# A change to a kernel

A Trainium2 kernel in raw Bass. Each change is traced through the code before it is run; then its result is given, and at the end why.

## The inputs

From the reference program:

~~~python
kernel_name = 'mk_gnn_resnorm_d1_gnn_r8_75daa1'
_drawn_inputs = setup_inputs
def setup_inputs(seed: int=0):
    np.random.seed(seed)
    _w = jnp.asarray
    def _rec_inputs():
        import jax
        import jax.numpy as jnp
        _gk = jax.random.key(seed)
        x = -6.415e-05 + 1 * jax.random.normal(jax.random.fold_in(_gk, 1), (6250, 512), jnp.float32)
        src = jax.random.randint(jax.random.fold_in(_gk, 2), (100000,), 0, 6250, jnp.int32)
        dst = jax.random.randint(jax.random.fold_in(_gk, 3), (100000,), 0, 6250, jnp.int32)
        _o = jnp.argsort(dst, stable=True)
        src = src[_o]
        dst = dst[_o]
        return (x, src, dst)
    x, src, dst = _rec_inputs()
    def _L0_gnn_setup():
        import jax, jax.numpy as jnp
        import numpy as np
        N, E, DM, H, DFF = (2500, 80000, 512, 8, 256)
        DK = DM // H
        def _layernorm(x, g, b, eps=1e-05):
            mu = jnp.mean(x, axis=-1, keepdims=True)
            var = jnp.mean(jnp.square(x - mu), axis=-1, keepdims=True)
            return (x - mu) * jax.lax.rsqrt(var + eps) * g + b
        key = jax.random.key(seed)
        ks = jax.random.split(key, 12)
        s = 0.02
        h = jax.random.normal(ks[0], (N, DM), dtype=jnp.float32)
        src = jax.random.randint(ks[1], (E,), 0, N, dtype=jnp.int32)
        dst = jnp.sort(jax.random.randint(ks[2], (E,), 0, N, dtype=jnp.int32))
        return {'h': h, 'src': src, 'dst': dst, 'Wq': jax.random.normal(ks[3], (DM, DM), dtype=jnp.float32) * s, 'Wk': jax.random.normal(ks[4], (DM, DM), dtype=jnp.float32) * s, 'Wv': jax.random.normal(ks[5], (DM, DM), dtype=jnp.float32) * s, 'Wo': jax.random.normal(ks[6], (DM, DM), dtype=jnp.float32) * s, 'ln1_g': jnp.ones((DM,), jnp.float32), 'ln1_b': jnp.zeros((DM,), jnp.float32), 'ln2_g': jnp.ones((DM,), jnp.float32), 'ln2_b': jnp.zeros((DM,), jnp.float32), 'W1': jax.random.normal(ks[7], (DM, DFF), dtype=jnp.float32) * s, 'b1': jnp.zeros((DFF,), jnp.float32), 'W2': jax.random.normal(ks[8], (DFF, DM), dtype=jnp.float32) * s, 'b2': jnp.zeros((DM,), jnp.float32)}
    _L0_gnn_all = _L0_gnn_setup()
    _L0_gnn_in = {k: v for k, v in _L0_gnn_all.items() if k in ('Wq', 'Wk', 'Wv', 'Wo', 'ln1_g', 'ln1_b', 'ln2_g', 'ln2_b', 'W1', 'b1', 'W2', 'b2')}
    del _L0_gnn_all
    return {'x': x, 'src': src, 'dst': dst, 'L0_gnn_Wq': _L0_gnn_in['Wq'], 'L0_gnn_Wk': _L0_gnn_in['Wk'], 'L0_gnn_Wv': _L0_gnn_in['Wv'], 'L0_gnn_Wo': _L0_gnn_in['Wo'], 'L0_gnn_ln1_g': _L0_gnn_in['ln1_g'], 'L0_gnn_ln1_b': _L0_gnn_in['ln1_b'], 'L0_gnn_ln2_g': _L0_gnn_in['ln2_g'], 'L0_gnn_ln2_b': _L0_gnn_in['ln2_b'], 'L0_gnn_W1': _L0_gnn_in['W1'], 'L0_gnn_b1': _L0_gnn_in['b1'], 'L0_gnn_W2': _L0_gnn_in['W2'], 'L0_gnn_b2': _L0_gnn_in['b2']}
def setup_inputs(seed=0):
    import zlib
    import numpy as np
    out = dict(_drawn_inputs(seed))
    spreads = {'L0_gnn_ln1_g': (1.0, 0.2),
     'L0_gnn_ln1_b': (0.0, 0.1),
     'L0_gnn_ln2_g': (1.0, 0.2),
     'L0_gnn_ln2_b': (0.0, 0.1),
     'L0_gnn_b1': (0.0, 0.752),
     'L0_gnn_b2': (0.0, 0.1)}
    factors = {'L0_gnn_Wq': 8.0, 'L0_gnn_Wk': 8.0}
    for name, (base, spread) in spreads.items():
        noise = np.random.default_rng([zlib.crc32(name.encode()), seed]).standard_normal(out[name].shape)
        drawn = base * np.exp(spread * noise) if base else spread * noise
        out[name] = jnp.asarray(drawn.astype(out[name].dtype))
    for name, factor in factors.items():
        out[name] = (out[name] * factor).astype(out[name].dtype)
    return out
~~~

## The kernel

This version passes the check below. Parts that the changes do not touch are left out, as marked.

~~~python
import concourse.bass as bass
from concourse import mybir
from contextlib import ExitStack
P = 128
NODES, EDGES, D, HEADS, DFF = 6250, 100000, 512, 8, 256
DK = D // HEADS
KC = D // P
FC = DFF // P
BLOCKS = -(-NODES // P)
TILES = 784
STEPS = 832
UN = 16
RUNS = 16
RL = STEPS // RUNS
RE = RL * P
GROUPS = 7
TROWS = GROUPS * P
XT = 53
W = D + HEADS
RING = 8
# ... lines 21 to 28 stand in the diff
    ds = bass.ds
    ctx = ExitStack()
    def sb(name, shape, dt=f32):
        return ctx.enter_context(nc.sbuf_tensor(name, shape, dt))
    def sem(name):
        return ctx.enter_context(nc.semaphore(name))
    def wait(eng, s, n):
        if not isinstance(n, int) or n > 0:
            eng.wait_ge(s, n)
            if eng is nc.gpsimd and not isinstance(n, int):
                eng.nop(nofuse=True)
    def repeat(eng, n, body, start=0):
        body(start)
        with eng.Fori(start + 1, n) as i:
            body(i)
    def load8(eng, regs, table, at):
        eng.load(regs, table[0:1, ds(at, 8)])
        return [eng.snap(r, min_val=0, max_val=BLOCKS - 1) for r in regs]
    def wait(eng, s, n):
        if not isinstance(n, int) or n > 0:
            eng.wait_ge(s, n)
            if eng is nc.gpsimd and not isinstance(n, int):
                eng.nop(nofuse=True)
    def repeat(eng, n, body, start=0):
        body(start)
        with eng.Fori(start + 1, n) as i:
            body(i)
    def load8(eng, regs, table, at):
        eng.load(regs, table[0:1, ds(at, 8)])
        return [eng.snap(r, min_val=0, max_val=BLOCKS - 1) for r in regs]
    def dram(name, shape, dt):
# ... lines 60 to 66 stand in the diff
    with ctx:
        R = sb("R", [P, BLOCKS * W])
        E = sb("E", [P, (RL + 1) * P])
        wq = sb("wq", [P, KC, D])
        wv = sb("wv", [P, KC, D])
        w1 = sb("w1", [P, KC, DFF])
        w2 = sb("w2", [P, FC, D])
        ring = sb("ring", [P, RING, D])
        prod = sb("prod", [P, 4, D])
        oh = sb("oh", [P, 2, 8, P])
        loc = sb("loc", [P, 2, 8 * P], bf16)
# ... lines 78 to 89 stand in the diff
        g1_col = sb("g1_col", [P, KC])
        o1_col = sb("o1_col", [P, KC])
        eps = sb("eps", [P, 1])
        est = sb("est", [P, HEADS, UN])
        junk = sb("junk", [P, DK])
        q_blk = R[:, :].rearrange("p (b w) -> p b w", w=W)
        wk = ring[:, 0:KC, :]
        e_all = E[:, 0:HEADS * STEPS].rearrange("p (h s) -> p h s", h=HEADS)
# ... lines 98 to 105 left out
        s_tT, s_tTc = sem("table_transposed"), sem("table_copied")
        s_rows, s_tst, s_tld = sem("table_rows_ready"), sem("table_rows_stored"), sem("block_rows_in")
        s_dc = sem("vector_chain")
        chain = [0]
        def link(dve, ins):
            chain[0] += 1
            ins.then_inc(s_dc, 1)
            dve.wait_ge(s_dc, chain[0])
        TB = 34 * W
        N3 = GROUPS * P
        def tmp(n, cols=N3):
            return R[:, TB + n * N3:TB + n * N3 + cols]
        last_i, lastf, key = (E[:, i * TILES:(i + 1) * TILES] for i in range(3))
        rows_i = tmp(0, 3 * N3).bitcast(i32).rearrange("p (g w) -> p g w", g=GROUPS)
        dstf = tmp(3).rearrange("p (g w) -> p g w", g=GROUPS)
# ... lines 121 to 127 stand in the diff
        iota_t = E[:, 4 * TILES:5 * TILES]
        iota_ti = E[:, 5 * TILES:6 * TILES].bitcast(i32)
# ... lines 130 to 132 left out
        x_tile = lambda t: a["xt"][ds(t, 1)].rearrange("a p k n -> p (a k) n")
        kout = prod[:, 0:2, :]
# ... lines 135 to 141 stand in the diff
                sp.dma_start(wq[:], a["wq"]).then_inc(s_w, 16)
                def load(t, slot):
                    wait(sp, s_kps, t - 1)
                    sp.dma_start(xt[:, slot], x_tile(t)).then_inc(s_x[slot], 16)
                def store(t, slot):
                    wait(sp, s_kout, t + 1)
                    sp.dma_start(k_tab[ds(t * P, P), :], kout[:, slot]).then_inc(s_kst[slot], 16)
                def pair(i):
                    for slot in range(2):
# ... lines 151 to 154 left out
                        if isinstance(t, int) and t == 1:
                            sp.dma_start(wv[:], a["wv"]).then_inc(s_w2, 16)
                            sp.dma_start(w1[:], a["w1"]).then_inc(s_w2, 16)
                            sp.dma_start(w2[:], a["w2"]).then_inc(s_w2, 16)
                        if not (isinstance(t, int) and t == 0):
                            store(t - 1, 1 - slot)
                pair(0)
# ... lines 162 to 172 stand in the diff
                with sp.Fori(8, BLOCKS // 2) as i:
                    pair(i)
# ... lines 175 to 196 left out
                def pair(i):
                    tile(i, 0)
                    tile(i, 1)
# ... lines 200 to 212 left out
            def _(act):
# ... lines 214 to 221 left out
                def pair(i):
                    tile(i, 0)
                    tile(i, 1)
                pair(0)
# ... lines 226 to 232 stand in the diff
            @block.gpsimd
            def _(pool):
                nc.gpsimd.memset(ident[:], 0.0).then_inc(s_pc, 1)
# ... lines 236 to 252 left out
            def _(dve):
# ... lines 254 to 276 left out
                for g in range(GROUPS):
                    ins = v.tensor_scalar(dstf[:, g, :], dstf[:, g, :], base[:, g:g + 1], None, ALU.subtract)
# ... lines 279 to 306 stand in the diff
                load_loc(sp, 1, 1)
                sp.dma_start(xt[:, 0], x_tile(0)).then_inc(s_xv, 16)
                def body(i):
                    for half in range(2):
                        n = 2 * i + 2 + half
                        wait(sp, s_oh, n - 1)
                        load_loc(sp, n, half)
                    wait(sp, s_vout, i + 1)
                    sp.dma_start(v_tab[ds(i * P, P), :], vout[:]).then_inc(s_vst, 16)
                    wait(sp, s_vst, 16 * (i + 1))
                    sp.dma_start(xt[:, 0], x_tile(i + 1)).then_inc(s_xv, 16)
# ... lines 318 to 324 left out
                def body(i):
                    for half in range(2):
                        s = UN * i + 8 * half
                        wait(pool, s_mul, s - 7)
                        nc.gpsimd.tensor_copy(idx[:, half, :], src_t[:, ds(s, 8)]).then_inc(s_idx, 1)
                        wait(pool, s_idx, 2 * i + half + 1)
                        for u in range(8):
                            wait(pool, s_mul, s + u - 7)
                            pool.indirect_dma_start(out=ring[:, u, :], out_offset=None, in_=k_tab,
                                                    in_offset=bass.IndirectOffsetOnAxis(ap=idx[:, half, u:u + 1], axis=0),
                                                    bounds_check=bound, oob_is_err=False).then_inc(s_k[u], 16)
# ... lines 336 to 359 left out
            def _(dve):
# ... lines 361 to 366 left out
                def body(i):
                    for u in range(UN):
# ... lines 369 to 374 left out
                        wait(dve, s_k[u % 8], 32 * i + 16 * (u // 8 + 1))
# ... lines 376 to 440 stand in the diff
                sp.dma_start(wq[:], a["wo"]).then_inc(s_wo, 16)
                for name, to in zip(("ln1_g", "ln1_b", "ln2_g", "ln2_b", "b2"), gains):
                    sp.dma_start(to, a[name].to_broadcast([P, D])).then_inc(s_wo, 16)
# ... lines 444 to 477 stand in the diff
                        ins = nc.tensor.matmul(ps_b[:, j:j + 1], w1[:, c, j * P:(j + 1) * P], o1_col[:, c:c + 1],
                                               start=(c == 0), stop=(c == KC - 1))
                ins.then_inc(s_bp, 1)
                for way in range(2):
                    pe.wait_ge(s_col, way + 1)
                    for n in range(2):
                        ins = nc.tensor.transpose(ps_c[0:1, 0, n * P:(n + 1) * P], cols[:, 2 * way + n:2 * way + n + 1], ident[:])
                    ins.then_inc(s_colT, 1)
                    pe.wait_ge(s_row, way + 1)
                    nc.tensor.matmul(ps_c[:, 1, 0:1], rows[0:1, 4 * way + 3, :], one[0:1, 0:1],
# ... lines 488 to 519 stand in the diff
                    v.tensor_copy(got, ps_c[0:1, 0, 0:P])
# ... lines 521 to 527 left out
                    else:
                        link(dve, v.tensor_tensor_scan(inc[:, ::-1], res[:, ::-1], got[:, ::-1], -BIG, ALU.add, ALU.max))
                        v.tensor_copy(heads(carry)[:, :, 0:RUNS - 1], heads(inc)[:, :, 1:RUNS]).then_inc(s_row, 1)
                    dve.wait_ge(s_rowT, way + 1)
                    link(dve, v.tensor_copy(cols[:, 4 + way:5 + way], ps_c[:, 1, 0:1]))
# ... lines 533 to 571 stand in the diff
                def weights(c, slot):
                    wait(act, s_exT, c - 1)
                    nc.scalar.activation(exs[:, slot, :], E[:, ds(c * P, P)], ACT.Exp, scale=DK ** -0.5).then_inc(s_exp, 1)
# ... lines 575 to 580 left out
                def body(i):
                    for par in range(2):
                        c = 2 * i + par
                        for j in range(UN):
                            s = UN * c + j
                            if j == 6:
                                weights(c + 1, 1 - par)
                            if j == 12:
                                copies(c + 1, 1 - par)
                            if j == 0:
# ... lines 591 to 597 stand in the diff
                            ins.then_inc(s_wa, 1)
                repeat(act, RL // 2, body)
            @block.tensor
            def _(pe):
# ... lines 602 to 607 left out
                def body(i):
                    for par in range(2):
                        c = 2 * i + par
                        for j in range(UN):
# ... lines 612 to 622 left out
                            nc.tensor.matmul(ps_a[:, j % 2, D:W], oht[:, j % 4, :],
                                             exl[:, par, :].rearrange("p (h j) -> p h j", h=HEADS)[:, :, j],
                                             start=True, stop=True).then_inc(s_pv, 1)
                repeat(pe, RL // 2, body)
            @block.vector
# ... lines 628 to 644 stand in the diff
                        v.tensor_copy(locr[:, par, :], loc_c[:, ds(c, 1), :].rearrange("p c j -> p (c j)")).then_inc(s_loc3, 1)
                        wait(dve, s_loc3, c + 1)
                        for j in range(UN):
                            s = UN * c + j
                            wait(dve, s_pv, s - 3)
                            v.tensor_scalar(oht[:, j % 4, :], iota_row[:], locr[:, par, j:j + 1], None,
# ... lines 651 to 666 stand in the diff
        names = ("rz", "an", "aT", "aTc", "o", "t1", "mv1", "sd1", "rs1", "n1", "x1b", "xT", "xTc",
                 "h", "hr", "f", "t2", "mv2", "sd2", "rs2", "n2", "y", "mv3", "sd3", "fin")
        (f_rz, f_an, f_aT, f_aTc, f_o, f_t1, f_mv1, f_sd1, f_rs1, f_n1, f_x1b, f_xT, f_xTc,
         f_h, f_hr, f_f, f_t2, f_mv2, f_sd2, f_rs2, f_n2, f_y, f_mv3, f_sd3, f_fin) = (sem("finish_" + n) for n in names)
        f_z, f_g1, f_g2, f_o2, f_nm3 = (sem("finish_" + n) for n in ("z", "g1", "g2", "o2", "nm3"))
# ... lines 672 to 675 left out
        an, aT, x1, x1T, x1b, t2 = (pairs(k) for k in range(6))
        xa, xb, outb = ([ring[:, 2 * k + n, :] for n in range(2)] for k in range(3))
        hT = [oh[:, 0, 2 * n:2 * n + 2, :].rearrange("p a w -> p (a w)") for n in range(2)]
        g1, ob, g2, o2, _ = gains
        wo = wq
# ... lines 681 to 687 stand in the diff
            def run(eng, period):
                for k in range(-1, 4):
                    period(k, k % 2)
# ... lines 691 to 697 stand in the diff
                def period(k, slot):
                    t = k + 1
                    if in_range(t):
                        p = 1 - slot
                        wait(sp, f_t1, t - 1)
                        sp.dma_start(xa[p], a["x"][ds(t * P, P), :]).then_inc(s_xa[p], 16)
                    t = k - 1
                    if in_range(t):
# ... lines 706 to 714 stand in the diff
                run(sp, period)
                store(BLOCKS - 1, 0, NODES - (BLOCKS - 1) * P)
                sp.wait_ge(s_st[0], 16 * (BLOCKS // 2 + 1))
                sp.wait_ge(s_st[1], 16 * (BLOCKS // 2))
            @block.tensor
# ... lines 720 to 762 left out
            def _(act):
                def root(s, src, done, n):
                    wait(act, src, n)
                    nc.scalar.activation(s[:, 8:9], s[:, 7:8], ACT.Sqrt, bias=eps[:]).then_inc(done, 1)
# ... lines 767 to 774 left out
                def period(k, slot):
                    t, p = k - 1, 1 - slot
                    if in_range(t):
                        wait(act, f_xT, t + 1)
                        wait(act, f_h, 2 * t - 2)
                        nc.scalar.activation(x1T[p], ps_xT[:], ACT.Copy).then_inc(f_xTc, 1)
# ... lines 781 to 786 stand in the diff
                    if in_range(k):
# ... lines 788 to 793 left out
                    if in_range(t):
# ... lines 795 to 811 stand in the diff
                        wait(pool, s_xb[p], 8 * (t - p) + 16)
                        nc.gpsimd.tensor_tensor(t2[p], t2[p], xb[p], ALU.add).then_inc(f_y, 1)
# ... lines 814 to 822 left out
            def _(dve):
                v = nc.vector
                def stats(ln, p, x, ready, n, done):
                    s = stat[ln][p]
                    wait(dve, ready, n)
                    v.bn_stats(s[:, 0:6], x).then_inc(f_bs[ln], 1)
                    wait(dve, f_bs[ln], n)
                    dve.nop(nofuse=True)
                    v.bn_aggr(s[:, 6:8], s[:, 0:6]).then_inc(done, 1)
                def scales(ln, p, ready, n, done):
                    s = stat[ln][p]
                    wait(dve, ready, n)
                    v.reciprocal(s[:, 9:10], s[:, 8:9]).then_inc(f_rc[ln], 1)
                    wait(dve, f_rc[ln], n)
                    v.tensor_scalar(s[:, 10:11], s[:, 6:7], s[:, 9:10], -1.0, ALU.mult, ALU.mult).then_inc(done, 1)
                def period(k, slot):
                    t, p = k - 2, slot
# ... lines 840 to 846 stand in the diff
                        z = q_blk[:, ds(t, 1), D:W].rearrange("p a w -> p (a w)")
                        wait(dve, f_an, t - 1)
# ... lines 849 to 862 stand in the diff
                        wait(dve, s_xa[p], 8 * (t - p) + 16)
                        wait(dve, f_g1, t - 1)
# ... lines 865 to 878 stand in the diff
    import concourse.bacc as bacc
# ... lines 880 to 911 left out
~~~

## The check

Each version is built for the chip and then run in the instruction-level simulator with its race detector on. The run must end, and the outputs must be finite and agree with the reference within bounds. A version can fail by a data race, a semaphore race, a deadlock, NaN or inf, wrong values, a read of memory that it has not written, or a refusal by the build. The simulator fills memory that was never written with NaN and refuses most reads of bytes that still belong to an earlier tile.

## Change 1, to the kernel above

~~~diff
--- before.py
+++ after.py
@@ -21,8 +21,8 @@
 SKIP = 20000
 BIG = 2.0 ** 126
 EPS = 1e-5
-SUM_HEADS = (4, 5)
-MUL_HEADS = (4, 4)
+SUM_HEADS = 4
+MUL_HEADS = 4
 def program(nc, a, out):
     f32, bf16, i32 = mybir.dt.float32, mybir.dt.bfloat16, mybir.dt.int32
     ALU, ACT, AX = mybir.AluOpType, mybir.ActivationFunctionType, mybir.AxisListType
@@ -60,7 +60,6 @@
         return nc.dram_tensor(name, shape, dt, kind="Internal").ap()
     k_tab = dram("k_tab", (BLOCKS * P, D), f32)
     v_tab = dram("v_tab", (RL * P, D), f32)
-    inv_d = dram("inv_d", (TROWS * P,), bf16)
     seg_d = dram("seg_d", (TROWS * P,), bf16)
     loc_d = dram("loc_d", (TROWS * P,), bf16)
     blk_d = dram("blk_d", (TROWS,), i32)
@@ -78,12 +77,13 @@
         xt = sb("xt", [P, 2, KC, P])
         vout = sb("vout", [P, D])
         src_t = sb("src_t", [P, TROWS], i32)
-        loc_t = sb("loc_t", [P, TROWS])
+        loc_t = sb("loc_t", [P, TROWS], bf16)
+        inv_t = sb("inv_t", [P, TROWS], bf16)
         blk1 = sb("blk1", [1, STEPS], i32)
         blk3 = sb("blk3", [1, STEPS], i32)
         idx = sb("idx", [P, 2, 8], i32)
         ident = sb("ident", [P, P])
-        iota_row = sb("iota_row", [P, P])
+        iota_row = sb("iota_row", [P, P], bf16)
         iota_col = sb("iota_col", [P, 1])
         one = sb("one", [1, 1])
         b1_col = sb("b1_col", [P, FC])
@@ -121,7 +121,7 @@
         prevf = tmp(4).rearrange("p (g w) -> p g w", g=GROUPS)
         srcf = tmp(5).rearrange("p (g w) -> p g w", g=GROUPS)
         valid = tmp(6).rearrange("p (g w) -> p g w", g=GROUPS)
-        packed = tmp(7, 3 * N3 // 2).bitcast(bf16).rearrange("p (k g w) -> p k g w", k=3, g=GROUPS)
+        packed = tmp(7, N3).bitcast(bf16).rearrange("p (k g w) -> p k g w", k=2, g=GROUPS)
         small = E[:, 3 * TILES:3 * TILES + 64]
         scol, tstep, bstep, base = (small[:, i * 8:i * 8 + GROUPS] for i in range(4))
         scol_i, tstep_i, bstep_i = (small[:, 32 + i * 8:32 + i * 8 + GROUPS].bitcast(i32) for i in range(3))
@@ -135,7 +135,7 @@
         x_tile = lambda t: a["xt"][ds(t, 1)].rearrange("a p k n -> p (a k) n")
         with nc.psum_tensor("ps_q", [P, 2, D], f32) as ps_q, \
                 nc.psum_tensor("ps_k", [P, 2, D], f32) as ps_k, \
-                nc.psum_tensor("ps_t", [P, 2, D], f32) as ps_t, nc.Block() as block:
+                nc.psum_tensor("ps_t", [P, 2, D], f32) as ps_t, nc.Block(no_gpsimd_drain=True) as block:
             @block.sync
             def _(sp):
                 sp.dma_start(last_i.bitcast(i32), a["tile_last"][0:1, :].to_broadcast([P, TILES])).then_inc(s_tin, 16)
@@ -162,11 +162,11 @@
                 with sp.Fori(1, 8) as i:
                     pair(i)
                 sp.wait_ge(s_rows, 1)
-                for n, t in enumerate((inv_d, seg_d, loc_d)):
+                for n, t in enumerate((seg_d, loc_d)):
                     sp.dma_start(t.rearrange("(g p w) -> p g w", p=P, w=P), packed[:, n]).then_inc(s_tst, 16)
                 with nc.allow_non_contiguous_dma(reason="896 block numbers, once"):
                     sp.dma_start(blk_d.rearrange("(g p) -> p g", p=P), bstep_i).then_inc(s_tst, 16)
-                    sp.wait_ge(s_tst, 64)
+                    sp.wait_ge(s_tst, 48)
                     sp.dma_start(blk1[:], blk_d[0:STEPS].rearrange("(a s) -> a s", a=1)).then_inc(s_tld, 16)
                     sp.dma_start(blk3[:].rearrange("a (c j) -> a c j", j=RUNS),
                                  blk_d[0:STEPS].rearrange("(a j c) -> a c j", a=1, j=RUNS)).then_inc(s_tld, 16)
@@ -226,7 +226,7 @@
                 with act.Fori(1, 12) as i:
                     pair(i)
                 act.wait_ge(s_tTc, 2 * GROUPS)
-                act.wait_ge(s_tst, 64)
+                act.wait_ge(s_tst, 48)
                 with act.Fori(12, BLOCKS // 2) as i:
                     pair(i)
                 tile(BLOCKS // 2, 0)
@@ -279,28 +279,29 @@
                 link(dve, ins)
                 link(dve, v.tensor_scalar(valid, dstf, 0.0, None, ALU.is_ge))
                 link(dve, v.scalar_tensor_tensor(valid, dstf, float(P - 1), valid, ALU.is_le, ALU.mult))
-                v.tensor_scalar(packed[:, 0], valid, 1.0, BIG, ALU.subtract, ALU.mult)
-                v.scalar_tensor_tensor(packed[:, 1], prevf, -BIG, valid, ALU.mult, ALU.mult)
+                v.scalar_tensor_tensor(packed[:, 0], prevf, -BIG, valid, ALU.mult, ALU.mult)
                 link(dve, v.scalar_tensor_tensor(dstf, dstf, -255.0, valid, ALU.add, ALU.mult))
                 link(dve, v.tensor_scalar_add(dstf, dstf, 255.0))
-                link(dve, v.tensor_copy(packed[:, 2], dstf))
+                link(dve, v.tensor_copy(packed[:, 1], dstf))
                 link(dve, v.tensor_scalar(valid, valid, -float(SKIP), float(SKIP), ALU.mult, ALU.add))
                 v.tensor_tensor(srcf, srcf, valid, ALU.add).then_inc(s_rows, 1)
                 for g in range(GROUPS):
                     for n, to in ((0, src_t), (1, loc_t)):
                         dve.wait_ge(s_tT, 2 * g + n + 1)
                         v.tensor_copy(to[:, g * P:(g + 1) * P], ps_t[:, n, 0:P]).then_inc(s_tTc, 1)
+                dve.wait_ge(s_tTc, 2 * GROUPS)
+                link(dve, v.tensor_scalar(inv_t[:], loc_t[:], float(P), -BIG, ALU.is_ge, ALU.mult))
         s_idx = sem("index_columns_ready")
         s_k = [sem(f"k_rows_in{i}") for i in range(RING)]
         s_loc = [sem(f"loc_in{i}") for i in range(2)]
         s_oh, s_qx, s_mul, s_sum = sem("onehot_ready"), sem("q_expanded"), sem("product_ready"), sem("scalar_heads_summed")
         s_red, s_xv, s_vps, s_vout, s_vst = (sem(n) for n in ("vector_heads_summed", "xt_for_v_in", "v_product_done", "v_copied", "v_stored"))
-        s_mc, s_ac = sem("vector_scores_moved"), sem("scalar_scores_moved")
+        s_mc = sem("scores_moved")
         def load_loc(sp, n, half):
             sp.dma_start(loc[:, half], loc_d[ds(n * 8 * P, 8 * P)].rearrange("(a w) -> a w", a=1)
                          .to_broadcast([P, 8 * P])).then_inc(s_loc[half], 16)
         with nc.psum_tensor("ps_qx", [P, 4, D], f32) as ps_qx, \
-                nc.psum_tensor("ps_v", [P, D], f32) as ps_v, nc.Block() as block:
+                nc.psum_tensor("ps_v", [P, D], f32) as ps_v, nc.Block(no_gpsimd_drain=True) as block:
             @block.sync
             def _(sp):
                 load_loc(sp, 0, 0)
@@ -376,65 +377,89 @@
                         wait(dve, s_sum, s - 3)
                         nc.vector.tensor_tensor(prod[:, u % 4, :], ps_qx[:, u % 4, :], ring[:, u % 8, :],
                                                 ALU.mult).then_inc(s_mul, 1)
-                        if u:
-                            sums(s - 1, u - 1)
-                    sums(UN * i + UN - 1, UN - 1)
-                    wait(dve, s_red, UN * i + UN)
-                    lo, hi = SUM_HEADS
-                    nc.vector.tensor_copy(e_all[:, 0:lo, ds(UN * i, UN)], est[:, 0:lo, :])
-                    nc.vector.tensor_copy(e_all[:, lo:hi, ds(UN * i, UN)].rearrange("p h (u two) -> p h u two", two=2)[:, :, :, 1],
-                                          est[:, lo:hi, 1::2]).then_inc(s_mc, 1)
-                    wait(dve, s_mc, i + 1)
+                        if not (isinstance(s, int) and s == 0):
+                            sums(s - 1, (u - 1) % UN)
+                        if u == 10:
+                            move(2 * i, 0)
+                        if u == 2 and not isinstance(i, int):
+                            move(2 * i - 1, 1)
                 def sums(s, u):
                     wait(dve, s_mul, s + 1)
-                    n = SUM_HEADS[u % 2]
-                    nc.vector.tensor_reduce(est[:, 0:n, u], prod[:, u % 4, 0:n * DK]
-                                            .rearrange("p (h d) -> p h d", h=n), AX.X, ALU.add).then_inc(s_red, 1)
+                    nc.vector.tensor_reduce(est[:, 0:SUM_HEADS, u], prod[:, u % 4, 0:SUM_HEADS * DK]
+                                            .rearrange("p (h d) -> p h d", h=SUM_HEADS), AX.X, ALU.add).then_inc(s_red, 1)
+                def move(n, half):
+                    wait(dve, s_red, 8 * n + 8)
+                    wait(dve, s_sum, 8 * n + 8)
+                    nc.vector.tensor_tensor(e_all[:, :, ds(8 * n, 8)], est[:, :, 8 * half:8 * half + 8],
+                                            inv_t[:, ds(8 * n, 8)].unsqueeze(1).to_broadcast([P, HEADS, 8]),
+                                            ALU.add).then_inc(s_mc, 1)
                 repeat(dve, RL, body)
+                sums(STEPS - 1, UN - 1)
+                move(2 * RL - 1, 1)
             @block.scalar
             def _(act):
                 def body(i):
                     for u in range(UN):
                         s = UN * i + u
                         wait(act, s_mul, s + 1)
-                        for h in range(SUM_HEADS[u % 2], HEADS):
+                        wait(act, s_mc, 2 * i - 1 + u // 8)
+                        for h in range(SUM_HEADS, HEADS):
                             part = prod[:, u % 4, h * DK:(h + 1) * DK]
                             ins = nc.scalar.activation(part, part, ACT.Copy,
                                                        accum_out=est[:, h, u:u + 1])
                         ins.then_inc(s_sum, 1)
-                    wait(act, s_sum, UN * i + UN)
-                    lo, hi = SUM_HEADS
-                    nc.scalar.activation(e_all[:, hi:HEADS, ds(UN * i, UN)], est[:, hi:HEADS, :], ACT.Copy)
-                    nc.scalar.activation(e_all[:, lo:hi, ds(UN * i, UN)].rearrange("p h (u two) -> p h u two", two=2)[:, :, :, 0],
-                                         est[:, lo:hi, 0::2], ACT.Copy).then_inc(s_ac, 1)
-                    wait(act, s_ac, i + 1)
                     wait(act, s_vps, i + 1)
                     nc.scalar.activation(vout[:], ps_v[:], ACT.Copy).then_inc(s_vout, 1)
                 repeat(act, RL, body)
         s_mi = sem("masks_in")
         s_sc, s_eT, s_eM = sem("scores_staged"), sem("scores_transposed"), sem("scores_masked")
         s_col, s_colT, s_row, s_rowT = sem("ends_ready"), sem("ends_transposed"), sem("carries_ready"), sem("carries_transposed")
-        s_wc, s_bp, s_fold = sem("columns_in"), sem("folded_bias_product"), sem("mlp_folded")
-        s_max = sem("maxima_done")
+        s_wc, s_bp = sem("columns_in"), sem("folded_bias_product")
+        s_max, s_any = sem("maxima_done"), sem("starts_summed")
         s_dead, s_zero, s_wo = sem("maxima_used"), sem("sums_cleared"), sem("late_weights_in")
         sc_t = R[:, 0:RE]
         mx_t = R[:, RE:2 * RE]
         seg_t = R[:, 2 * RE:2 * RE + RE // 2 + 2].bitcast(bf16)
-        inv_t = R[:, 2 * RE + RE // 2 + 2:3 * RE + 2].bitcast(bf16)
-        work_end = 3 * RE + 2
-        stage = prod[:, 0:2, 0:2 * P]
+        work_end = 2 * RE + RE // 2 + 2
+        stage = prod[:, 0:2, :]
         cols = est[:, 0, 0:8]
         rows = oh[0:1, 0, :, :]
         e_runs = e_all.rearrange("p h (j c) -> p c h j", c=RL)
+        def units(eng, unit):
+            def pair(i):
+                unit(2 * i, 0)
+                unit(2 * i + 1, 1)
+            repeat(eng, RL // 8, pair)
+            unit(RL // 4 - 1, 0)
         gains = [wv[:, c, :] for c in range(4)] + [vout[:]]
+        cut = 4352
+        z1, z2 = 5400, 11600
+        sc_any = E[:, 0:z2 - z1]
+        s_v = [sem(f"v_rows_in{i}") for i in range(RING)]
+        s_idx3 = sem("v_index_columns_ready")
+        src_c = src_t[:, 0:STEPS].rearrange("p (j c) -> p c j", c=RL)
+        def gather8(pool, i, q, bound):
+            par, half = divmod(q, 2)
+            s = 2 * UN * i + 8 * q
+            wait(pool, s_wd, s - 7)
+            wait(pool, s_wa, s - 7)
+            nc.gpsimd.tensor_copy(idx[:, half, :], src_c[:, ds(2 * i + par, 1), 8 * half:8 * half + 8]
+                                  .rearrange("p c j -> p (c j)")).then_inc(s_idx3, 1)
+            wait(pool, s_idx3, 4 * i + q + 1)
+            for u in range(8):
+                wait(pool, s_wd, s + u - 7)
+                wait(pool, s_wa, s + u - 7)
+                pool.indirect_dma_start(out=ring[:, u, :], out_offset=None, in_=v_tab,
+                                        in_offset=bass.IndirectOffsetOnAxis(ap=idx[:, half, u:u + 1], axis=0),
+                                        bounds_check=bound, oob_is_err=False).then_inc(s_v[u], 16)
+        s_wd, s_wa = sem("vector_heads_weighted"), sem("scalar_heads_weighted")
         with nc.psum_tensor("ps_e", [P, 2, D], f32) as ps_e, \
                 nc.psum_tensor("ps_c", [P, 2, D], f32) as ps_c, \
-                nc.psum_tensor("ps_b", [P, D], f32) as ps_b, nc.Block() as block:
+                nc.psum_tensor("ps_b", [P, D], f32) as ps_b, nc.Block(no_gpsimd_drain=True) as block:
             @block.sync
             def _(sp):
                 for h in range(HEADS):
                     at = slice(h * RUNS, (h + 1) * RUNS)
-                    sp.dma_start(inv_t[at, 0:RE], inv_d[0:RUNS * RE].rearrange("(j w) -> j w", j=RUNS)).then_inc(s_mi, 16)
                     sp.dma_start(seg_t[at, 0:RE], seg_d[0:RUNS * RE].rearrange("(j w) -> j w", j=RUNS)).then_inc(s_mi, 16)
                     with nc.allow_non_contiguous_dma(reason="the first slot of the next run, 16 values"):
                         sp.dma_start(seg_t[at, RE:RE + 1], seg_d[RE:(RUNS + 1) * RE].rearrange("(j w) -> j w", j=RUNS)[:, 0:1]).then_inc(s_mi, 16)
@@ -444,34 +469,37 @@
                 for name, to in (("b1", b1_col), ("g1_col", g1_col), ("o1_col", o1_col)):
                     sp.dma_start(to[:], a[name]).then_inc(s_wc, 16)
                 sp.wait_ge(s_wc, 48)
-                sp.wait_ge(s_mi, 16 * 3 * HEADS)
+                sp.wait_ge(s_mi, 16 * 2 * HEADS)
                 sp.wait_ge(s_wo, 16 * 6)
             @block.scalar
             def _(act):
-                def body(i):
-                    for slot in range(2):
-                        n = 2 * i + slot
-                        wait(act, s_eT, n - 1)
-                        nc.scalar.activation(stage[:, slot, :].rearrange("p (c h j) -> p c h j", c=2, h=HEADS),
-                                             e_runs[:, ds(2 * n, 2), :, :], ACT.Copy).then_inc(s_sc, 1)
-                repeat(act, RL // 4, body)
+                def unit(n, slot):
+                    wait(act, s_eT, n - 1)
+                    nc.scalar.activation(stage[:, slot, :].rearrange("p (c h j) -> p c h j", c=4, h=HEADS),
+                                         e_runs[:, ds(4 * n, 4), :, :], ACT.Copy).then_inc(s_sc, 1)
+                units(act, unit)
+                act.wait_ge(s_mi, 16 * 2 * HEADS)
+                for way in range(2):
+                    nc.scalar.activation(mx_t, seg_t[:, way:RE + way], ACT.Copy, scale=2.0 ** -20,
+                                         accum_out=cols[:, 2 * way + 1:2 * way + 2]).then_inc(s_any, 1)
+                    act.wait_ge(s_any, way + 1)
                 act.wait_ge(s_bp, 1)
                 for j in range(FC):
                     nc.scalar.activation(b1_col[:, j:j + 1], ps_b[:, j:j + 1], ACT.Identity, bias=b1_col[:, j:j + 1])
                 for c in range(KC):
-                    nc.scalar.activation(w1[:, c, :], w1[:, c, :], ACT.Copy, scale=g1_col[:, c:c + 1]).then_inc(s_fold, 1)
+                    nc.scalar.activation(w1[:, c, :], w1[:, c, :], ACT.Copy, scale=g1_col[:, c:c + 1])
+                act.wait_ge(s_dead, 2)
+                nc.scalar.activation(R[:, z1:z2], sc_any, ACT.Copy, scale=0.0).then_inc(s_zero, 1)
             @block.tensor
             def _(pe):
-                def body(i):
-                    for slot in range(2):
-                        n = 2 * i + slot
-                        wait(pe, s_sc, n + 1)
-                        wait(pe, s_eM, n - 1)
-                        for c in range(2):
-                            ins = nc.tensor.transpose(ps_e[:, slot, c * P:(c + 1) * P],
-                                                      stage[:, slot, c * P:(c + 1) * P], ident[:])
-                        ins.then_inc(s_eT, 1)
-                repeat(pe, RL // 4, body)
+                def unit(n, slot):
+                    wait(pe, s_sc, n + 1)
+                    wait(pe, s_eM, n - 1)
+                    for c in range(4):
+                        ins = nc.tensor.transpose(ps_e[:, slot, c * P:(c + 1) * P],
+                                                  stage[:, slot, c * P:(c + 1) * P], ident[:])
+                    ins.then_inc(s_eT, 1)
+                units(pe, unit)
                 pe.wait_ge(s_wc, 48)
                 for j in range(FC):
                     for c in range(KC):
@@ -488,32 +516,32 @@
                                      start=True, stop=True).then_inc(s_rowT, 1)
             @block.gpsimd
             def _(pool):
+                gather8(pool, 0, 0, BLOCKS * P - 1)
                 nc.gpsimd.memset(R[:, work_end:BLOCKS * W], 0.0).then_inc(s_zero, 1)
                 pool.wait_ge(s_wo, 16 * 6)
                 nc.gpsimd.tensor_tensor(gains[1], gains[1], gains[4], ALU.add)
                 pool.wait_ge(s_max, 1)
-                nc.gpsimd.tensor_tensor(E[:, RE // 2:RE], sc_t[:, RE // 2:RE], mx_t[:, RE // 2:RE], ALU.subtract).then_inc(s_dead, 1)
+                nc.gpsimd.tensor_tensor(E[:, cut:RE], sc_t[:, cut:RE], mx_t[:, cut:RE], ALU.subtract).then_inc(s_dead, 1)
                 pool.wait_ge(s_dead, 2)
-                nc.gpsimd.memset(R[:, RE + RE // 2:work_end], 0.0).then_inc(s_zero, 1)
+                nc.gpsimd.memset(R[:, z2:work_end], 0.0).then_inc(s_zero, 1)
             @block.vector
             def _(dve):
                 v = nc.vector
-                dve.wait_ge(s_mi, 16 * 3 * HEADS)
-                def body(i):
-                    for slot in range(2):
-                        n = 2 * i + slot
-                        wait(dve, s_eT, n + 1)
-                        v.tensor_tensor(sc_t[:, ds(2 * P * n, 2 * P)], ps_e[:, slot, 0:2 * P],
-                                        inv_t[:, ds(2 * P * n, 2 * P)], ALU.add).then_inc(s_eM, 1)
-                repeat(dve, RL // 4, body)
-                dve.wait_ge(s_eM, RL // 2)
+                def unit(n, slot):
+                    wait(dve, s_eT, n + 1)
+                    v.tensor_copy(sc_t[:, ds(4 * P * n, 4 * P)], ps_e[:, slot, :]).then_inc(s_eM, 1)
+                units(dve, unit)
+                dve.wait_ge(s_eM, RL // 4)
+                dve.wait_ge(s_mi, 16 * 2 * HEADS)
                 for way, (reset, data) in enumerate(((seg_t[:, 0:RE], sc_t),
                                                          (seg_t[:, RE:0:-1], mx_t[:, ::-1]))):
                     end = RE - 1 if way == 0 else 0
                     trial = E[:, 0:RE] if way == 0 else E[:, 0:RE][:, ::-1]
                     link(dve, v.tensor_tensor_scan(trial, reset, data, -BIG, ALU.add, ALU.max))
                     v.tensor_copy(cols[:, 2 * way:2 * way + 1], E[:, end:end + 1])
-                    v.tensor_reduce(cols[:, 2 * way + 1:2 * way + 2], reset, AX.X, ALU.min).then_inc(s_col, 1)
+                    dve.wait_ge(s_any, 2)
+                    v.tensor_scalar(cols[:, 2 * way + 1:2 * way + 2], cols[:, 2 * way + 1:2 * way + 2],
+                                    0.0, -BIG, ALU.is_lt, ALU.mult).then_inc(s_col, 1)
                     dve.wait_ge(s_colT, way + 1)
                     got, res, inc, carry = (rows[0:1, 4 * way + n, :] for n in range(4))
                     heads = lambda r: r.rearrange("a (h j) -> a h j", h=HEADS)
@@ -533,39 +561,26 @@
                     link(dve, v.tensor_tensor_scan(mx_t if way == 0 else mx_t[:, ::-1], reset, data,
                                                    cols[:, 4 + way:5 + way], ALU.add, ALU.max))
                 v.memset(E[:, RE:RE + P], 0.0).then_inc(s_max, 1)
-                v.tensor_tensor(E[:, 0:RE // 2], sc_t[:, 0:RE // 2], mx_t[:, 0:RE // 2], ALU.subtract).then_inc(s_dead, 1)
+                v.tensor_tensor(E[:, 0:cut], sc_t[:, 0:cut], mx_t[:, 0:cut], ALU.subtract).then_inc(s_dead, 1)
                 dve.wait_ge(s_dead, 2)
-                v.memset(R[:, 0:RE + RE // 2], 0.0).then_inc(s_zero, 1)
-        s_v = [sem(f"v_rows_in{i}") for i in range(RING)]
-        s_idx3, s_loc3, s_oh3 = sem("v_index_columns_ready"), sem("loc_columns_ready"), sem("v_onehot_ready")
+                v.memset(R[:, 0:z1], 0.0).then_inc(s_zero, 1)
+        s_loc3, s_oh3 = sem("loc_columns_ready"), sem("v_onehot_ready")
         s_exp, s_exT, s_exc = sem("weights_ready"), sem("weights_transposed"), sem("weights_copied")
-        s_wd, s_wa, s_pv, s_acc = sem("vector_heads_weighted"), sem("scalar_heads_weighted"), sem("step_summed"), sem("step_added")
-        src_c = src_t[:, 0:STEPS].rearrange("p (j c) -> p c j", c=RL)
+        s_pv, s_acc = sem("step_summed"), sem("step_added")
         loc_c = loc_t[:, 0:STEPS].rearrange("p (j c) -> p c j", c=RL)
         oht = oh[:, 0, 0:4, :]
         exs = oh[:, 0, 4:6, :]
         exl = oh[:, 0, 6:8, :]
         locr = est[:, 0:2, :]
         with nc.psum_tensor("ps_a", [P, 2, 2 * D], f32) as ps_a, \
-                nc.psum_tensor("ps_ex", [P, 2, D], f32) as ps_ex, nc.Block() as block:
+                nc.psum_tensor("ps_ex", [P, 2, D], f32) as ps_ex, nc.Block(no_gpsimd_drain=True) as block:
             @block.gpsimd
             def _(pool):
                 bound = pool.to_reg(BLOCKS * P - 1)
                 def body(i):
                     for q in range(4):
-                        par, half = divmod(q, 2)
-                        s = 2 * UN * i + 8 * q
-                        wait(pool, s_wd, s - 7)
-                        wait(pool, s_wa, s - 7)
-                        nc.gpsimd.tensor_copy(idx[:, half, :], src_c[:, ds(2 * i + par, 1), 8 * half:8 * half + 8]
-                                              .rearrange("p c j -> p (c j)")).then_inc(s_idx3, 1)
-                        wait(pool, s_idx3, 4 * i + q + 1)
-                        for u in range(8):
-                            wait(pool, s_wd, s + u - 7)
-                            wait(pool, s_wa, s + u - 7)
-                            pool.indirect_dma_start(out=ring[:, u, :], out_offset=None, in_=v_tab,
-                                                    in_offset=bass.IndirectOffsetOnAxis(ap=idx[:, half, u:u + 1], axis=0),
-                                                    bounds_check=bound, oob_is_err=False).then_inc(s_v[u], 16)
+                        if not (isinstance(i, int) and q == 0):
+                            gather8(pool, i, q, bound)
                 repeat(pool, RL // 2, body)
             @block.scalar
             def _(act):
@@ -591,7 +606,7 @@
                                 wait(act, s_exc, c + 1)
                             wait(act, s_v[j % 8], 32 * c + 16 * (j // 8 + 1))
                             wait(act, s_pv, s - 3)
-                            for h in range(MUL_HEADS[j % 2], HEADS):
+                            for h in range(MUL_HEADS, HEADS):
                                 ins = nc.scalar.activation(prod[:, j % 4, h * DK:(h + 1) * DK],
                                                            ring[:, j % 8, h * DK:(h + 1) * DK], ACT.Copy,
                                                            scale=exl[:, par, h * RUNS + j:h * RUNS + j + 1])
@@ -628,17 +643,18 @@
             def _(dve):
                 v = nc.vector
                 regs = [dve.alloc_register(f"dve_blk{u}") for u in range(8)]
-                dve.wait_ge(s_zero, 3)
-                blk = {}
-                def add(i, n):
-                    s = 2 * UN * i + n
-                    if n % 8 == 0:
-                        blk[0] = load8(dve, regs, blk3, s)
-                    to = q_blk[:, ds(blk[0][n % 8], 1), :].rearrange("p a w -> p (a w)")
+                dve.wait_ge(s_zero, 4)
+                late = [dve.alloc_register(f"dve_late{u}") for u in range(4)]
+                def add(s, n, blk):
+                    to = q_blk[:, ds(blk, 1), :].rearrange("p a w -> p (a w)")
                     wait(dve, s_pv, s + 1)
                     wait(dve, s_acc, s)
                     v.tensor_tensor(to, to, ps_a[:, n % 2, 0:W], ALU.add).then_inc(s_acc, 1)
+                def last_two(s):
+                    dve.load(late, blk3[0:1, ds(s - 4, 4)])
+                    return [dve.snap(r, min_val=0, max_val=BLOCKS - 1) for r in late[2:]]
                 def body(i):
+                    before = None if isinstance(i, int) else last_two(2 * UN * i)
                     for par in range(2):
                         c = 2 * i + par
                         wait(dve, s_oh3, UN * (c - 1))
@@ -651,16 +667,21 @@
                                             ALU.is_equal).then_inc(s_oh3, 1)
                             wait(dve, s_exc, c + 1)
                             wait(dve, s_v[j % 8], 32 * c + 16 * (j // 8 + 1))
-                            n = MUL_HEADS[j % 2]
+                            n = MUL_HEADS
                             v.tensor_tensor(prod[:, j % 4, 0:n * DK].rearrange("p (h d) -> p h d", h=n),
                                             ring[:, j % 8, 0:n * DK].rearrange("p (h d) -> p h d", h=n),
                                             ps_ex[:, par, 0:P].rearrange("p (h j) -> p h j", h=HEADS)[:, 0:n, j:j + 1]
                                             .to_broadcast([P, n, DK]), ALU.mult).then_inc(s_wd, 1)
-                            if UN * par + j >= 2:
-                                add(i, UN * par + j - 2)
-                    add(i, 2 * UN - 2)
-                    add(i, 2 * UN - 1)
+                            n = UN * par + j - 2
+                            if n >= 0:
+                                if n % 8 == 0:
+                                    blk = load8(dve, regs, blk3, 2 * UN * i + n)
+                                add(s - 2, n, blk[n % 8])
+                            elif before:
+                                add(s - 2, n % 2, before[n + 2])
                 repeat(dve, RL // 2, body)
+                for n, blk in enumerate(last_two(STEPS)):
+                    add(STEPS - 2 + n, n, blk)
         s_xa = [sem(f"x_for_residual1_in{i}") for i in range(2)]
         s_xb = [sem(f"x_for_residual2_in{i}") for i in range(2)]
         s_st = [sem(f"out_stored{i}") for i in range(2)]
@@ -681,7 +702,7 @@
         zr = est[:, 0:2, 0:HEADS]
         stat = [[est[:, 2 + ln * 2 + n, :] for n in range(2)] for ln in range(3)]
         in_range = lambda t: not isinstance(t, int) or 0 <= t < BLOCKS
-        with ExitStack() as banks, nc.Block() as block:
+        with ExitStack() as banks, nc.Block(no_gpsimd_drain=True) as block:
             pb = lambda name: banks.enter_context(nc.psum_tensor(name, [P, D], f32))
             ps_aT, ps_o, ps_xT, ps_h0, ps_h1, ps_f = (pb(n) for n in ("ps_aT", "ps_o", "ps_xT", "ps_h0", "ps_h1", "ps_f"))
             ps_h = (ps_h0, ps_h1)
@@ -691,7 +712,7 @@
                 with eng.Fori(2, BLOCKS // 2) as i:
                     period(2 * i, 0)
                     period(2 * i + 1, 1)
-                for k in range(BLOCKS - 1, BLOCKS + 2):
+                for k in range(BLOCKS - 1, BLOCKS + 3):
                     period(k, k % 2)
             @block.sync
             def _(sp):
@@ -706,9 +727,9 @@
                         p = 1 - slot
                         wait(sp, f_y, t - 1)
                         sp.dma_start(xb[p], a["x"][ds(t * P, P), :]).then_inc(s_xb[p], 16)
-                    t = k - 3
-                    if in_range(t):
-                        store(t, 1 - slot, P)
+                    t = k - 4
+                    if in_range(t) and not (isinstance(t, int) and t == BLOCKS - 1):
+                        store(t, slot, P)
                 def store(t, p, n):
                     wait(sp, f_fin, t + 1)
                     sp.dma_start(out[ds(t * P, n), :], outb[p][0:n, :]).then_inc(s_st[p], 16)
@@ -781,6 +802,9 @@
                     t, p = k - 2, slot
                     if in_range(t):
                         root(stat[1][p], f_mv2, f_sd2, t + 1)
+                    if in_range(k - 3):
+                        root(stat[2][1 - slot], f_mv3, f_sd3, k - 2)
+                    if in_range(t):
                         norm(stat[1][p], t2[p], f_rs2, f_n2, t + 1)
                     if in_range(k - 1):
                         hidden(k - 1, 1 - slot, 0)
@@ -795,17 +819,12 @@
                         wait(act, f_aT, t + 1)
                         wait(act, f_o, t - 1)
                         nc.scalar.activation(aT[p], ps_aT[:], ACT.Copy).then_inc(f_aTc, 1)
-                    t, p = k - 2, slot
-                    if in_range(t):
-                        root(stat[2][p], f_mv3, f_sd3, t + 1)
                 run(act, period)
             @block.gpsimd
             def _(pool):
                 def period(k, slot):
                     t, p = k - 2, slot
                     if in_range(t):
-                        wait(pool, f_n2, t + 1)
-                        nc.gpsimd.tensor_tensor(t2[p], t2[p], g2, ALU.mult).then_inc(f_g2, 1)
                         wait(pool, f_g2, t + 1)
                         nc.gpsimd.tensor_tensor(t2[p], t2[p], o2, ALU.add).then_inc(f_o2, 1)
                         wait(pool, f_o2, t + 1)
@@ -840,7 +859,13 @@
                     if in_range(t):
                         wait(dve, f_f, t + 1)
                         wait(dve, f_x1b, t + 1)
+                        wait(dve, f_fin, t - 1)
                         v.tensor_tensor(t2[p], ps_f[:], x1b[p], ALU.add).then_inc(f_t2, 1)
+                    t, p = k - 3, 1 - slot
+                    if in_range(t):
+                        stats(2, p, t2[p], f_y, t + 1, f_mv3)
+                    t, p = k - 2, slot
+                    if in_range(t):
                         stats(1, p, t2[p], f_t2, t + 1, f_mv2)
                     t, p = k + 1, 1 - slot
                     if in_range(t):
@@ -849,14 +874,26 @@
                         v.tensor_scalar_max(zr[:, p, :], z, 1e-30).then_inc(f_z, 1)
                         wait(dve, f_z, t + 1)
                         v.reciprocal(zr[:, p, :], zr[:, p, :]).then_inc(f_rz, 1)
+                    if in_range(k - 3):
+                        scales(2, 1 - slot, f_sd3, k - 2, f_nm3)
+                    if in_range(k - 2):
+                        scales(1, slot, f_sd2, k - 1, f_rs2)
+                    if in_range(t):
                         wait(dve, f_rz, t + 1)
                         wait(dve, f_aT, t - 1)
                         v.tensor_tensor(an[p].rearrange("p (h d) -> p h d", h=HEADS),
                                         q_blk[:, ds(t, 1), 0:D].rearrange("p a (h d) -> p (a h) d", h=HEADS),
                                         zr[:, p, :].unsqueeze(2).to_broadcast([P, HEADS, DK]), ALU.mult).then_inc(f_an, 1)
+                    t, p = k - 3, 1 - slot
+                    if in_range(t):
+                        wait(dve, f_nm3, t + 1)
+                        wait(dve, s_st[p], 8 * (t - p))
+                        v.tensor_scalar(outb[p], t2[p], stat[2][p][:, 9:10], stat[2][p][:, 10:11],
+                                        ALU.mult, ALU.add).then_inc(f_fin, 1)
                     t, p = k - 2, slot
                     if in_range(t):
-                        scales(1, p, f_sd2, t + 1, f_rs2)
+                        wait(dve, f_n2, t + 1)
+                        v.tensor_tensor(t2[p], t2[p], g2, ALU.mult).then_inc(f_g2, 1)
                     t, p = k, slot
                     if in_range(t):
                         wait(dve, f_o, t + 1)
@@ -865,14 +902,6 @@
                         v.tensor_tensor(x1[p], ps_o[:], xa[p], ALU.add).then_inc(f_t1, 1)
                         stats(0, p, x1[p], f_t1, t + 1, f_mv1)
                         scales(0, p, f_sd1, t + 1, f_rs1)
-                    t, p = k - 2, slot
-                    if in_range(t):
-                        stats(2, p, t2[p], f_y, t + 1, f_mv3)
-                        scales(2, p, f_sd3, t + 1, f_nm3)
-                        wait(dve, f_nm3, t + 1)
-                        wait(dve, s_st[p], 8 * (t - p))
-                        v.tensor_scalar(outb[p], t2[p], stat[2][p][:, 9:10], stat[2][p][:, 10:11],
-                                        ALU.mult, ALU.add).then_inc(f_fin, 1)
                 run(dve, period)
 def kernel(**inputs):
     import numpy as np
~~~

### Trace

1. Hunks in order.
 - `SUM_HEADS`, `MUL_HEADS`: scalars of 4.
 - `inv_d` is dropped; `loc_t` and `iota_row` become bf16; `inv_t` [128, 896] bf16 is new.
 - `packed` shrinks to two planes and `s_tst` totals 48.
 - All five blocks take `no_gpsimd_drain=True`.
 - Block 1, vector: builds `inv_t` from `loc_t`.
 - Block 2: `move` adds `inv_t` into `e_all`; `sums` crosses trips; `s_ac` goes.
 - Block 3: four-column units in `ps_e`, `s_any` sums on scalar, an early `gather8`, the subtraction split at `cut`, zeroing split at `z1`, `z2`; `s_fold` goes.
 - Block 4: the last two adds carry into the next trip, with registers `late`.
 - Block 5: the third norm moves one period later, the g2 product moves to vector, one more period.

2. Space and packing. `loc_t` plus `inv_t` take 1792+1792 bytes, the old 3584; `iota_row` shrinks. `tmp(7, N3)` is 896 words, so 1792 bf16 = 2×7×128. Three stores of 16 give 48, matching both waits.

3. Is `inv_t` right? Invalid slots carry 255, valid ones 0 to 127, all exact in bf16. `ALU.is_ge` against 128 times `-BIG` gives −2^126 or zero, exact. `wait_ge(s_tTc, 14)` follows the fourteen copies, so `loc_t` is complete. It is transposed like `src_t`: row is the slot, column the step, which is the layout of `e_all`. The writer of `iota_row` lies in left-out lines; 0 to 127 are exact in bf16, and the printed compare takes it with an fp32 scalar.

4. Block 2, trip 0: `sums(0)` runs at u=1, and `move(0,0)` at u=10 waits `s_red` 8 and `s_sum` 8. Vector has issued sums through step 9, and scalar needs only `s_mul` for steps 0 to 7. `move(2*i-1, 1)` is skipped for the integer trip. Trip 1: u=0 runs `sums(15, 15)`; u=2 runs `move(1,1)`, waiting for 16. Last: `sums(831, 15)` and `move(103,1)`, columns 824 to 831.
 Can scalar overwrite `est` early? At trip i its wait is `2*i - 1 + u // 8`: for i=1 it needs 1 before columns 0 to 7 and 2 before 8 to 15, exactly moves 0 and 1. A cycle? Move 1 needs `s_sum` 16, and steps 8 to 15 need `s_mc` 0 only. None.
 Vector's own overwrite: column 0 is rewritten at u=1 of the next trip behind `s_mul` of a product issued after the u=10 move; column 8 at u=9 behind the product of u=8, issued after the u=2 move. Both are ordered even without the removed `wait(dve, s_mc, i + 1)`.

5. Block 3 units: `RL//8` = 6 pairs make units 0 to 11, then unit 12 on slot 0; 13×512 = 6656 = RE. Each slot of `ps_e` is one 2 KiB bank, and waits of n−1 protect the two slots of `stage` and `ps_e`. The mask is already in the scores; transposing −2^126 stays finite.

6. Do the start sums equal the old minimum? `seg_t` holds −2^126 or zero; scaled by 2^-20, up to 6656 terms stay below 2^119. `ALU.is_lt` times `-BIG` restores the minimum, and minus zero yields no mask. The discard output goes to `mx_t`; vector first writes `mx_t` after `wait_ge(s_any, 2)`. `cols` has no other writer in those columns.

7. Zeroing: 0:5400 vector, 5400:11600 scalar, 11600:16642 pool, 16642:25480 pool at the start. `seg_t` ends at 16642 exactly. Four increments meet `wait_ge(s_zero, 4)`. Scalar, vector and pool wait `s_dead` 2, after the last reads of `sc_t` and `mx_t`. Scalar multiplies E[0:6200] by zero: could that be NaN? Both subtract parts cover it (cut 4352 to 6656 by pool), and the scan keeps each state at or above its datum, about −2^126, so differences stay finite.
 Dropping `s_fold`: scalar alone folds `w1`, after `s_bp`, and the tensor engine reads it next in block 5.

8. Early gather: `ring` has no other printed user in block 3 (`stage` is `prod`). For i=0, q=0 all user waits are negative and skipped; `s_idx3` reaches 1 before the DMAs. Block 4 skips that pair only for the integer trip, and its next copy waits for 2, so the count runs on. Sp waits `s_vst` per store in the printed loop; its tail is left out. `bounds_check` is an integer here and a register in blocks 2 and 4; the printed lines do not settle the builder's view.

9. Missing drain: which pool writes lacked a wait? In block 3 `gains[1]` has no increment, but later pool work does, and vector waits `s_zero` 4. The Trainium skill's GPSIMD page says the Pool queue is FIFO, yet a core may begin the next instruction while others lag; completion is signalled when all eight are done, and each core reaches the final memset after its share of the add. Pool's part of E is covered by `s_dead`. Block 1's pool lines are mostly left out.

10. Block 4: at s=32, `last_two(32)` reads blocks of steps 28 to 31 and keeps 30 and 31. j=0 gives n=−2, slot 0, step 30; j=1 gives step 31, slot 1. At j=2, n=0 loads eight. The end adds 830 and 831. At s=32 the wait is `s_pv` 29; adds through step 29 are already issued by s=31, so the two PSUM slots keep moving and no cycle forms.

11. Block 5, period k: t2 of k−2 waits `f_fin` k−3, so fin of k−4 is done, the slot's prior user. Stats 2 of k−3 use the other slot after `f_y`. Scalar runs root 1, root 2, then norm; vector issues stats 2 and stats 1 first, then scales 2, scales 1. Norm needs `f_rs2`, given before vector waits `f_n2`. Pool then sees `f_g2`. No cycle.
 Stores: `store(k-4, slot)` follows fin at k−1; fin of t waits 8(t−p), met by store t−2 at period t+2. Periods end at 51: fin 48 runs there, store 47 runs there, and the partial store of 48 follows on slot 0.

12. The riskiest new access is the reuse of `est` across trips, closed by scalar's `s_mc` wait and the `s_mul` waits in `sums`; next is the gather ahead of its block, closed by `s_idx3` and `s_v`. Residual doubt is over the undrained pool and the integer bound. The forecast is a pass.

Verdict before the run: it passes the check (chance of passing: 79 in 100).

### Result

The version passed the check.

## Why change 1 passed

A near version failed with a data race:

~~~text
RaceCondition: Single-core race (core 0)
WRITE(E) without proper synchronization with prior op READ(E) which is DVE instruction #5426, but this WRITE is only synchronized with DVE instructions through #5425.
[cut]
~~~

From that version to this one:

~~~diff
--- before.py
+++ after.py
@@ -735,5 +735,4 @@
                     sp.dma_start(out[ds(t * P, n), :], outb[p][0:n, :]).then_inc(s_st[p], 16)
                 run(sp, period)
-                store(BLOCKS - 2, 1, P)
                 store(BLOCKS - 1, 0, NODES - (BLOCKS - 1) * P)
                 sp.wait_ge(s_st[0], 16 * (BLOCKS // 2 + 1))
@@ -861,4 +860,5 @@
                         wait(dve, f_f, t + 1)
                         wait(dve, f_x1b, t + 1)
+                        wait(dve, f_fin, t - 1)
                         v.tensor_tensor(t2[p], ps_f[:], x1b[p], ALU.add).then_inc(f_t2, 1)
                     t, p = k - 3, 1 - slot
~~~

Vector writes and reads `t2` two tiles apart on one slot. In period k, `v.tensor_tensor(t2[p], ps_f[:], x1b[p], ALU.add)` reuses the slot that the final `tensor_scalar` of tile k−4 read in period k−1. With t = k−2, `wait(dve, f_fin, t - 1)` demands k−3 finished tiles, 0 to k−4, which is exactly that read.

The near version lacked this wait, and its message reports a WRITE(E) not ordered after a DVE READ(E). The lines of `pairs` are left out, so `t2` lying in E is likely. The message names neither line.

The tail fits best. Normally Vector's later `wait(dve, ready, n)` on `f_t1` in `stats(0, ...)` also covers the earlier read. From k = 49 that branch is out of range. There the last Vector instruction before the read of tile 46 is the `f_rs2` product, which the wait on `f_n2` covers through ScalarE: "through #5425", with the read as #5426. At k = 50 the write for tile 48 hits that slot.

The deciding rule comes from the message read together with the added Vector wait, since the message does not name the writing engine: the detector wants a completed-read ordering, and issue order on the Vector engine is not enough.

On a chip. No chip run of this version is shown, and a pass in the simulator leaves that open.

The trace in hindsight. Step 11 decided it: its `f_fin` count closes the slot reuse that failed in the near version, though step 12 ranked `est` as riskiest. Step 8's "all user waits are negative" is false: for u=7, s + u - 7 is 0, skipped all the same. Step 6's "`cols` has no other writer in those columns" is false: Vector's `tensor_scalar` rewrites columns 1 and 3, after `s_any` reaches 2. Step 8's "its next copy waits for 2" is also wrong: in `gather8` that copy raises `s_idx3` to 2, and the DMAs after it wait for 2. Step 9 credits the FIFO queue to the wrong page: the PSUM page states it, while the GPSIMD page gives only the cores' lag and the completion rule. The other recounted numbers hold. The result settles, for the check, step 8's integer `bounds_check`, step 9's missing Pool drain and step 3's `iota_row`. Steps 3, 8 and 9 leaned on left-out lines.

To carry over. When a pipelined loop moves a tile's last read one period later, check that the next writer of that slot waits for that read's count, and recheck the tail periods, where skipped branches remove waits that gave the order by accident.
